# A change to a kernel

A Trainium2 kernel in raw Bass. Each change is traced through the code before it is run; then its result is given, and at the end why.

## The inputs

From the reference program:

~~~python
kernel_name = 'mk_xattn_seq_d1_seqx_r4_1e631f'
~~~

The reference program's inputs, by name, type and shape:

~~~text
x: float32 [32, 256, 256]
ctx_768: float32 [32, 256, 192]
L0_xattn_ln1_g: float32 [256]
L0_xattn_ln1_b: float32 [256]
L0_xattn_ln2_g: float32 [256]
L0_xattn_ln2_b: float32 [256]
L0_xattn_ln3_g: float32 [256]
L0_xattn_ln3_b: float32 [256]
L0_xattn_sa_wq: float32 [256, 1024]
L0_xattn_sa_wk: float32 [256, 1024]
L0_xattn_sa_wv: float32 [256, 1024]
L0_xattn_sa_wo: float32 [1024, 256]
L0_xattn_sa_bo: float32 [256]
L0_xattn_ca_wq: float32 [256, 1024]
L0_xattn_ca_wk: float32 [192, 1024]
L0_xattn_ca_wv: float32 [192, 1024]
L0_xattn_ca_wo: float32 [1024, 256]
L0_xattn_ca_bo: float32 [256]
L0_xattn_ff_w1: float32 [256, 2048]
L0_xattn_ff_b1: float32 [2048]
L0_xattn_ff_w2: float32 [1024, 256]
L0_xattn_ff_b2: float32 [256]
~~~

## The kernel

This version passes the check below. Parts that the changes do not touch are left out, as marked.

~~~python
from contextlib import ExitStack
from concourse import mybir
F32 = mybir.dt.float32
F32R = mybir.dt.float32r
ALU = mybir.AluOpType
ACT = mybir.ActivationFunctionType
AX_X = mybir.AxisListType.X
P = 128
D = 256
DK = D // P
S = 256
IT = S // P
H = 16
DH = 64
# ... lines 15 to 24 stand in the diff
DFF = 4 * D
FT = DFF // P
WCOLS = 2048
# ... lines 28 to 42 stand in the diff
            return self.total - self._size(DRAIN)
        return self.before_loop
# ... lines 45 to 76 stand in the diff
    if not (isinstance(value, int) and value <= 0):
        eng.wait_ge(sem, value)
def over_batches(eng, batches, iteration, unroll=1):
# ... lines 80 to 86 left out
def block_kernel(nc, x, ctx, ln1_g, ln1_b, ln2_g, ln2_b, ln3_g, ln3_b, sa_wq, sa_wk, sa_wv, sa_wo, sa_bo,
                 ca_wq, ca_wk, ca_wv, ca_wo, ca_bo, ff_w1, ff_b1, ff_w2, ff_b2, out):
    B = x.shape[0]
    DC = ctx.shape[2]
    stack = ExitStack()
    with stack:
        def sb(name, shape, dt=F32):
            return stack.enter_context(nc.sbuf_tensor(name, shape, dt))
        def psum(name, shape):
            return stack.enter_context(nc.psum_tensor(name, shape, F32))
        def sem(name):
            return stack.enter_context(nc.semaphore(name))
        x_sa = nc.dram_tensor("x_sa_dram", (B, S, D), F32).ap()
        x_ca = nc.dram_tensor("x_ca_dram", (B, S, D), F32).ap()
        s_ps = psum("s_ps", [P, 2, 2, IT * S])
        pt_ps = psum("pt_ps", [P, 2, 2 * S])
        unit_ps = psum("unit_ps", [P, 2, 2 * S])
# ... lines 104 to 111 stand in the diff
        neg_half = sb("neg_half", [P, IT])
        eps = sb("eps", [P, IT])
        x_ln = sb("x_ln", [P, IT, D])
        x_n = sb("x_n", [P, IT, D])
        ctx_in = sb("ctx_in", [P, IT, DK * P])
        x_res = sb("x_res", [P, IT, D])
        x_rb = sb("x_rb", [P, IT, D])
        x_out = sb("x_out", [P, IT, D])
        bn = sb("bn", [P, IT, 6])
# ... lines 121 to 135 stand in the diff
        a_lo = sb("a_lo", [P, PAIRS, S], F32R)
        gate = sb("gate", [P, 2, S])
        PARAMS = 16 * 8
        const_ready = sem("const_ready")
        ident_zero = sem("ident_zero")
        norm_ld = sem("norm_ld")
        param_ld = sem("param_ld")
# ... lines 143 to 145 left out
        class NormSemaphores:
            def __init__(self, name):
                self.x_ld = sem(f"{name}_x_ld")
                self.res_ld = sem(f"{name}_res_ld")
# ... lines 150 to 161 stand in the diff
                super().__init__(name)
                self.norm, self.x_in, self.x_to, self.weights, self.w0, self.before = norm, x_in, x_to, weights, w0, before
# ... lines 164 to 170 stand in the diff
                self.v_full = sem(f"{name}_v_full")
                self.s_full = sem(f"{name}_s_full")
                self.max_done = sem(f"{name}_max_done")
                self.exp_done = sem(f"{name}_exp_done")
                self.inv_done = sem(f"{name}_inv_done")
                self.norm_done = sem(f"{name}_norm_done")
                self.pt_full = sem(f"{name}_pt_full")
                self.pt_left = sem(f"{name}_pt_left")
                self.pt_right = sem(f"{name}_pt_right")
                self.o_full = sem(f"{name}_o_full")
                self.a_hi_done = sem(f"{name}_a_hi_done")
                self.wo_full = sem(f"{name}_wo_full")
                self.unit_done = sem(f"{name}_unit_done")
        class FeedForwardPass(NormSemaphores):
# ... lines 185 to 191 stand in the diff
                self.u_hi = sem(f"{name}_u_hi")
                self.u_lo = sem(f"{name}_u_lo")
                self.w2_full = sem(f"{name}_w2_full")
                self.y_done = sem(f"{name}_y_done")
        sa = AttentionPass("sa", 0, x, x_sa, False, [(sa_wq, SCALE), (sa_wk, 1.0), (sa_wv, 1.0), (sa_wo, 1.0)], 0, None)
        ca = AttentionPass("ca", 1, x_sa, x_ca, True, [(ca_wq, SCALE), (ca_wk, 1.0), (ca_wv, 1.0), (ca_wo, 1.0)], 4, sa)
        ff = FeedForwardPass("ff", 2, x_ca)
        passes = (sa, ca)
        after = {sa: ca, ca: ff}
        w1_v = ff_w1.rearrange("(k p) n -> p k n", p=P)
        staged = [(w, scale, slot) for ph in passes for slot, (w, scale) in enumerate(ph.weights)]
        staged += [(w1_v[:, 0, :], 1.0, 0), (w1_v[:, 1, :], 1.0, 1), (ff_w2, 1.0, 2)]
        assert DC - P == P // 2
        def w_pieces(n):
# ... lines 206 to 208 left out
            if w.shape[0] == DC:
                last = slice(DA, 2 * DA)
                return [(w[0:P, :], slice(0, P), slice(0, DA)), (w[P:, :], LEFT, last), (w[P:, :], RIGHT, last)]
# ... lines 212 to 225 stand in the diff
            return (ph, t + 1) if "nxt" in parts and not (parts == FILL and ph is not sa) else None
        def tiles(a):
            return a.rearrange("(i p) d -> p i d", p=P)
        def f32(a):
            return a.bitcast(F32)
        block = stack.enter_context(nc.Block())
        @block.sync
        def _(sp):
# ... lines 234 to 248 left out
            def attention(ph):
                def iteration(t, parts, _parity):
# ... lines 251 to 257 left out
                    if "prv" in parts:
                        sp.wait_ge(ph.unit_done, ph.units.through(t, ("wo", 1, 1), parts))
                        sp.dma_start(tiles(ph.x_to[t - 1]), x_out[:]).then_inc(ph.stored, 16)
                        sp.wait_ge(ph.stored, 16 * t)
                    if "cur" in parts:
                        at_least(sp, ph.xrb_done, t)
# ... lines 264 to 271 stand in the diff
                load_weight(n)
            load_norm(1, ln2_g, ln2_b, param_ld)
            load_norm(2, ln3_g, ln3_b, param_ld)
            sp.dma_start(b1_col[:], ff_b1.rearrange("(k p) -> p k", p=P),
                         allow_slow_non_contiguous=True).then_inc(param_ld, 16)
# ... lines 277 to 293 left out
        def _(pe):
            def three(a_hi, a_lo, b_hi, b_lo):
                return [(a_hi, b_hi), (a_hi, b_lo), (a_lo, b_hi)]
            def product(dst, terms, start=True, stop=True):
                for n, (a, b) in enumerate(terms):
                    last = nc.tensor.matmul(dst, a, b, start=start and n == 0, stop=stop and n == len(terms) - 1)
                return last
            def attention(ph):
# ... lines 302 to 308 stand in the diff
                        for n, (q, k) in enumerate(((qk_hi, qk_hi), (qk_hi, qk_lo), (qk_lo, qk_hi))):
                            for hd, part in enumerate((LEFT, RIGHT)):
                                last = nc.tensor.matmul(s_ps[:, m % 2, hd, it * S:(it + 1) * S], q[part, r, 0, rows],
                                                        k[part, r, 1, :], start=n == 0, stop=n == 2)
                    last.then_inc(ph.s_full, 1)
                def transpose_probs(t, m):
                    g = t * PAIRS + m
                    pe.wait_ge(ph.norm_done, g + 1)
                    at_least(pe, ph.pt_left, g)
                    at_least(pe, ph.pt_right, g)
                    for hd in range(2):
# ... lines 320 to 340 stand in the diff
                        m = unit[1]
                        if parts == FILL and m == 0:
                            pe.wait_ge(w_done, ph.w0 + 2)
                        cols = slice(m * P, (m + 1) * P)
                        product(bank[:, 0:S], projection(0, cols, 0, slice(0, S)))
# ... lines 346 to 352 stand in the diff
                                [term for m in range(half * HALF, (half + 1) * HALF)
# ... lines 354 to 366 stand in the diff
                        if parts == FILL and jt == 0:
                            pe.wait_ge(w_done, ph.w0 + 3)
                        rows = slice(jt * P, (jt + 1) * P)
                        cols = slice(c * HALF * P, (c + 1) * HALF * P)
                        product(bank, [(h, w) for w, h in projection(2, cols, ph.kv, rows)]).then_inc(ph.v_full, 1)
                    else:
# ... lines 373 to 378 left out
                        src = (x_n, ctx_in)[side]
                        for n, k in enumerate(chunks):
                            for it in range(IT):
                                last = nc.tensor.transpose(bank[:, n * S + it * P:n * S + (it + 1) * P],
                                                           src[:, it, k * P:(k + 1) * P], ident[:])
                        last.then_inc(ph.x_full, 1)
# ... lines 385 to 403 stand in the diff
                        pe.wait_ge(w_done, ph.w0 + 4)
                over_batches(pe, B, iteration)
# ... lines 406 to 419 left out
            def down(b, m):
# ... lines 421 to 423 left out
                for it, bank in enumerate((unit_ps[:, 0, :], unit_ps[:, 1, :])):
# ... lines 425 to 428 left out
                    if m == FT - 1:
                        last.then_inc(ff.w2_full, 1)
            def iteration(t, parts, parity):
                if parts == START:
                    pe.wait_ge(w_done, len(staged) - 1)
# ... lines 434 to 441 stand in the diff
                                                           x_n[:, it, k * P:(k + 1) * P], ident[:])
                        last.then_inc(ff.x_full, 1)
# ... lines 444 to 451 left out
        def _(act):
            def split_weight(n):
                act.wait_ge(stage_ld[n % STAGES], 16 * sum(len(w_pieces(k)) for k in range(n % STAGES, n + 1, STAGES)))
                _, scale, slot = staged[n]
                nc.scalar.activation(w_hi[:, slot, :], w_stage[:, n % STAGES, :], ACT.Copy, scale=scale).then_inc(w_hi_done, 1)
            def attention(ph):
                def split_probs(t, m):
                    act.wait_ge(ph.pt_full, t * PAIRS + m + 1)
                    nc.scalar.copy(pT[:, m % 2, 0, :], pt_ps[:, 0, :]).then_inc(ph.pt_left, 1)
# ... lines 461 to 469 stand in the diff
                    bank = unit_ps[:, ph.units.bank(unit, parts), :]
                    if unit[0] == "qk":
                        act.wait_ge(ph.qk_full, b * PAIRS + unit[1] + 1)
# ... lines 473 to 512 stand in the diff
            act.wait_ge(param_ld, PARAMS)
            def gelu(t, m):
                g = t * FT + m
                act.wait_ge(ff.p_full, g + 1)
                at_least(act, ff.hid_done, g - 1)
                nc.scalar.activation(gate[:, m % 2, :], s_ps[:, m % 4 // 2, m % 2, S:2 * S], ACT.Gelu,
                                     bias=b1_col[:, FT + m:FT + m + 1]).then_inc(ff.gate_done, 1)
# ... lines 520 to 522 left out
            def iteration(t, parts, parity):
                for m in range(FT):
                    if "cur" in parts:
                        gelu(t, m)
                        if m:
# ... lines 528 to 538 stand in the diff
            def split_weight(n):
                dve.wait_ge(w_hi_done, n + 1)
                _, scale, slot = staged[n]
                nc.vector.scalar_tensor_tensor(w_lo[:, slot, :], w_stage[:, n % STAGES, :], scale, f32(w_hi[:, slot, :]),
                                               ALU.mult, ALU.subtract).then_inc(w_done, 1)
            def norm_statistics(ph, b):
                dve.wait_ge(ph.x_ld, 16 * (b + 1))
# ... lines 546 to 580 stand in the diff
                    if unit[0] == "qk":
                        r = unit[1] % RING
                        dve.wait_ge(ph.qk_hi, b * PAIRS + unit[1] + 1)
# ... lines 584 to 592 stand in the diff
                        op = nc.vector.tensor_copy(v_f[:, jt, c * PAIRS:(c + 1) * PAIRS, :], bank.rearrange("p (h d) -> p h d", d=DH))
# ... lines 594 to 601 stand in the diff
                            op = nc.vector.tensor_tensor(dst[rows, side, k, :], bank[rows, n * S:(n + 1) * S],
                                                         f32(hT_hi[rows, side, k, :]), ALU.subtract)
                    else:
                        _, half, it = unit
                        dve.wait_ge(ph.wo_full, 4 * b + 2 * half + it + 1)
                        if half == 0:
                            dve.wait_ge(ph.xrb_done, b + 1)
                            op = nc.vector.tensor_tensor(x_out[:, it, :], bank[:, 0:D], x_rb[:, it, :], ALU.add)
                        else:
                            dve.wait_ge(ph.unit_done, ph.units.through(t, ("wo", 0, it), parts))
# ... lines 612 to 652 stand in the diff
            def gated(t, m):
                g = t * FT + m
                dve.wait_ge(ff.gate_done, g + 1)
# ... lines 656 to 658 left out
            def iteration(t, parts, parity):
                for m in range(FT):
# ... lines 661 to 667 left out
                    if m == 1 and "prv" in parts:
                        dve.wait_ge(ff.xrb_done, t)
                        for it, bank in enumerate((unit_ps[:, 0, :], unit_ps[:, 1, :])):
                            dve.wait_ge(ff.w2_full, IT * (t - 1) + it + 1)
                            nc.vector.tensor_tensor(x_out[:, it, :], bank[:, 0:D], x_rb[:, it, :], ALU.add).then_inc(ff.y_done, 1)
                    if m == 2 and nxt:
# ... lines 674 to 685 stand in the diff
            nc.gpsimd.memset(neg_half[:], -0.5).then_inc(const_ready, 1)
            nc.gpsimd.memset(eps[:], EPS).then_inc(const_ready, 1)
            nc.gpsimd.memset(ident[:], 0.0).then_inc(ident_zero, 1)
# ... lines 689 to 697 left out
            def residual(ph, b, bias):
                pool.wait_ge(ph.res_ld, 16 * (b + 1))
                nc.gpsimd.tensor_tensor(x_rb[:], x_res[:], out_bias[:, bias:bias + 1, :].broadcast_to([P, IT, D]),
                                        ALU.add).then_inc(ph.xrb_done, 1)
# ... lines 702 to 720 stand in the diff
            def hidden_lo(t, m):
                pool.wait_ge(ff.u_hi, t * FT + m + 1)
                nc.gpsimd.tensor_tensor(a_lo[:, m, :], hid[:, m % 2, :], f32(a_hi[:, m, :]), ALU.subtract).then_inc(ff.u_lo, 1)
# ... lines 724 to 751 left out
~~~

## The check

Each version is built for the chip and then run in the instruction-level simulator with its race detector on. The run must end, and the outputs must be finite and agree with the reference within bounds. A version can fail by a data race, a semaphore race, a deadlock, NaN or inf, wrong values, a read of memory that it has not written, or a refusal by the build. The simulator fills memory that was never written with NaN and refuses most reads of bytes that still belong to an earlier tile.

## Change 1, to the kernel above

~~~diff
--- before.py
+++ after.py
@@ -15,10 +15,8 @@
 DA = H * DH
 PAIRS = H // 2
 HALF = PAIRS // 2
-LEAD = 2
+STEPS = PAIRS // 2
 RING = 4
-T_LAG, O_LAG = 2, 3
-X_STEP = PAIRS - LEAD
 STAGES = 4
 EPS = 1e-5
 SCALE = DH ** -0.5
@@ -28,15 +26,15 @@
 FILL, START, STEADY, LAST, DRAIN = ("nxt",), ("cur", "nxt"), ("prv", "cur", "nxt"), ("prv", "cur"), ("prv",)
 LEFT, RIGHT = slice(0, DH), slice(DH, 2 * DH)
 class Units:
-    def __init__(self, x_units, batches):
-        self.order = [unit for m in range(PAIRS) for unit in units_of(m, x_units)]
+    def __init__(self, batches):
+        self.order = [unit for n in range(STEPS) for group in units_of(n) for unit in group]
         self.batches = batches
         self.before_loop = self._size(FILL) + self._size(START)
         self.total = self.before_loop + (batches - 2) * len(self.order) + self._size(LAST) + self._size(DRAIN)
         assert len(self.order) % 2 == 0
     def _size(self, parts):
         return sum(part in parts for _, part in self.order)
-    def _ahead(self, t, parts):
+    def _ahead(self, parts):
         if parts in (FILL, START):
             return self._size(FILL) if parts == START else 0
         if parts == DRAIN:
@@ -45,32 +43,28 @@
     def _place(self, unit, parts):
         return [u for u, part in self.order if part in parts].index(unit)
     def through(self, t, unit, parts):
-        n = self._ahead(t, parts) + self._place(unit, parts) + 1
+        n = self._ahead(parts) + self._place(unit, parts) + 1
         return (t - 1) * len(self.order) + n if parts in (STEADY, LAST) else n
     def ahead(self, t, parts):
-        n = self._ahead(t, parts)
+        n = self._ahead(parts)
         return (t - 1) * len(self.order) + n if parts in (STEADY, LAST) else n
-    def through_qk(self, t, m, parts):
-        if m >= LEAD:
-            return self.through(t, ("qk", m), parts)
+    def through_qk(self, t, n, parts):
+        if n:
+            return self.through(t, ("qk", 2 * n + 1), parts)
         before = [u for u, part in self.order if part in (FILL if parts == START else STEADY)]
-        return self.ahead(t, parts) - (len(before) - before.index(("qk", m)) - 1)
+        return self.ahead(t, parts) - (len(before) - before.index(("qk", 1)) - 1)
     def bank(self, unit, parts):
-        return (self._ahead(None, parts) + self._place(unit, parts)) % 2
-def units_of(m, x_units):
-    other = [(("v", 0, 1), "cur"), (("wo", 0, 0), "prv"), (("wo", 0, 1), "prv"), (("v", 1, 0), "cur"),
-             (("v", 1, 1), "cur"), (("wo", 1, 0), "prv"), (("wo", 1, 1), "prv"), (("v", 0, 0), "nxt")][m]
-    qk = (("qk", m + LEAD), "cur") if m < PAIRS - LEAD else (("qk", m + LEAD - PAIRS), "nxt")
-    o = (("o", m - O_LAG), "cur") if m >= O_LAG else (("o", m - O_LAG + PAIRS), "prv")
-    return [(("x", i), "nxt") for i in range(x_units if m == X_STEP else 0)] + [other, qk, o]
-def units_around(m, x_units, in_x_step):
-    ahead, before = in_x_step if m == X_STEP else (0, 3) if m == X_STEP - 1 else (0, 2)
-    units = units_of(m, x_units)
-    return units[:ahead], units[ahead:ahead + before], units[ahead + before:]
-def pair_behind(t, m, lag, parts):
-    if m >= lag:
-        return (t, m - lag) if "cur" in parts else None
-    return (t - 1, m - lag + PAIRS) if "prv" in parts else None
+        return (self._ahead(parts) + self._place(unit, parts)) % 2
+def units_of(n):
+    return (([(("qk", 2), "cur")], [(("qk", 3), "cur"), (("wo", 0, 0), "prv")], [(("wo", 0, 1), "prv"), (("o", 3), "prv")]),
+           ([(("qk", 4), "cur")], [(("qk", 5), "cur"), (("v", 1, 0), "cur")], [(("v", 1, 1), "cur"), (("o", 0), "cur")]),
+           ([(("qk", 6), "cur")], [(("qk", 7), "cur"), (("wo", 1, 0), "prv"), (("x", 0), "nxt")],
+            [(("wo", 1, 1), "prv"), (("x", 1), "nxt"), (("o", 1), "cur")]),
+           ([(("qk", 0), "nxt")], [(("qk", 1), "nxt"), (("v", 0, 0), "nxt")], [(("v", 0, 1), "nxt"), (("o", 2), "cur")]))[n]
+def step_behind(t, n, parts):
+    if n:
+        return (t, n - 1) if "cur" in parts else None
+    return (t - 1, STEPS - 1) if "prv" in parts else None
 def batch_of(t, part):
     return t - 1 if part == "prv" else t if part == "cur" else t + 1
 def at_least(eng, sem, value):
@@ -104,8 +98,8 @@
         w_hi = sb("w_hi", [P, 4, WCOLS], F32R)
         w_lo = sb("w_lo", [P, 4, WCOLS], F32R)
         w_stage = sb("w_stage", [P, STAGES, WCOLS])
-        ln_gain = sb("ln_gain", [P, 3, D])
-        ln_bias = sb("ln_bias", [P, 3, D])
+        ln_gain = sb("ln_gain", [P, 3, DK])
+        ln_bias = sb("ln_bias", [P, 3, DK])
         b1_col = sb("b1_col", [P, 2 * FT])
         out_bias = sb("out_bias", [P, 3, D])
         ident = sb("ident", [P, P])
@@ -121,15 +115,16 @@
         mean_var = sb("mean_var", [P, IT, 2])
         var_eps = sb("var_eps", [P, IT])
         rstd = sb("rstd", [P, IT])
+        hT = sb("hT", [P, DK, S])
         hT_hi = sb("hT_hi", [P, 2, DK, S], F32R)
         hT_lo = sb("hT_lo", [P, 2, DK, S], F32R)
         qk_hi = sb("qk_hi", [P, RING, 2, S], F32R)
         qk_lo = sb("qk_lo", [P, RING, 2, S], F32R)
         v_f = sb("v_f", [P, IT, H, DH])
-        probs = sb("probs", [P, 2, 2 * IT, S])
-        neg_max = sb("neg_max", [P, 2, 2 * IT])
-        row_sum = sb("row_sum", [P, 2, 2 * IT])
-        row_inv = sb("row_inv", [P, 2, 2 * IT])
+        probs = sb("probs", [P, RING, 2 * IT, S])
+        neg_max = sb("neg_max", [P, RING, 2 * IT])
+        row_sum = sb("row_sum", [P, RING, 2 * IT])
+        row_inv = sb("row_inv", [P, RING, 2 * IT])
         pT = sb("pT", [P, 2, 2, 2 * S])
         hid = sb("hid", [P, 2, S])
         a_hi = sb("a_hi", [P, PAIRS, S], F32R)
@@ -150,12 +145,12 @@
                 self.stored = sem(f"{name}_stored")
                 self.bn_done = sem(f"{name}_bn_done")
                 self.stats_done = sem(f"{name}_stats_done")
-                self.scaled = sem(f"{name}_scaled")
                 self.eps_done = sem(f"{name}_eps_done")
                 self.rstd_ready = sem(f"{name}_rstd_ready")
                 self.ln_done = sem(f"{name}_ln_done")
                 self.x_full = sem(f"{name}_x_full")
                 self.x_hi = sem(f"{name}_x_hi")
+                self.x_lo = sem(f"{name}_x_lo")
                 self.xrb_done = sem(f"{name}_xrb_done")
         class AttentionPass(NormSemaphores):
             def __init__(self, name, norm, x_in, x_to, has_ctx, weights, w0, before):
@@ -164,7 +159,8 @@
                 self.has_ctx = has_ctx
                 self.kv = 1 if has_ctx else 0
                 self.x_parts = [(0, range(DK)), (1, range(DK))] if has_ctx else [(0, range(k, k + 1)) for k in range(DK)]
-                self.units = Units(len(self.x_parts), B)
+                self.h_parts = sum(side == 0 for side, _ in self.x_parts)
+                self.units = Units(B)
                 self.ctx_ld = sem(f"{name}_ctx_ld")
                 self.qk_full = sem(f"{name}_qk_full")
                 self.qk_hi = sem(f"{name}_qk_hi")
@@ -185,7 +181,7 @@
             def __init__(self, name, norm, x_in):
                 super().__init__(name)
                 self.norm, self.x_in, self.has_ctx = norm, x_in, False
-                self.x_lo = sem(f"{name}_x_lo")
+                self.h_done = sem(f"{name}_h_done")
                 self.p_full = sem(f"{name}_p_full")
                 self.gate_done = sem(f"{name}_gate_done")
                 self.hid_done = sem(f"{name}_hid_done")
@@ -212,14 +208,13 @@
             return [(w.rearrange("(k p) n -> p k n", p=P), slice(0, P), slice(0, WCOLS))]
         def weights_after(ph):
             return range(ph.w0 + 4, min(ph.w0 + 8, len(staged)))
-        def splits(ph, m, parts):
-            place = {(FILL, X_STEP): [2], (START, 1): [3]}
-            if not ph.before:
-                place |= {(FILL, X_STEP - 1): [0], (FILL, X_STEP): [1, 2]}
-            return [ph.w0 + n for n in place.get((parts, m), [])]
-        def splits_after(ph, m, parts):
-            place = {(DRAIN, 0): 0, (DRAIN, O_LAG): 1}.get((parts, m))
-            return [] if place is None else [weights_after(ph)[place]]
+        def splits(ph, n, parts):
+            place = {(START, 1): [3]} if ph.before else {(FILL, 3): [2], (START, 1): [3]}
+            return [ph.w0 + k for k in place.get((parts, n), [])]
+        def splits_before(ph, n, parts):
+            return [ph.w0, ph.w0 + 1] if (parts, n) == (FILL, STEPS - 1) and not ph.before else []
+        def splits_after(ph, n, parts):
+            return [weights_after(ph)[n]] if parts == DRAIN and n < 3 else []
         def next_norm(ph, t, parts):
             if parts == LAST and ph in after:
                 return after[ph], 0
@@ -264,8 +259,8 @@
                         sp.dma_start(x_res[:], tiles(ph.x_in[t])).then_inc(ph.res_ld, 16)
                 over_batches(sp, B, iteration)
             def load_norm(i, g, b, landed):
-                sp.dma_start(ln_gain[:, i, :], g.unsqueeze(0).broadcast_to([P, D])).then_inc(landed, 16)
-                sp.dma_start(ln_bias[:, i, :], b.unsqueeze(0).broadcast_to([P, D])).then_inc(landed, 16)
+                sp.dma_start(ln_gain[:, i, :], g.rearrange("(k p) -> p k", p=P), allow_slow_non_contiguous=True).then_inc(landed, 16)
+                sp.dma_start(ln_bias[:, i, :], b.rearrange("(k p) -> p k", p=P), allow_slow_non_contiguous=True).then_inc(landed, 16)
             load_inputs(sa, 0)
             load_norm(0, ln1_g, ln1_b, norm_ld)
             for n in range(4):
@@ -302,7 +297,8 @@
                 def scores(t, m, parts):
                     g = t * PAIRS + m
                     r = m % RING
-                    pe.wait_ge(ph.unit_done, ph.units.through_qk(t, m, parts))
+                    if m % 2 == 0:
+                        pe.wait_ge(ph.unit_done, ph.units.through_qk(t, m // 2, parts))
                     at_least(pe, ph.exp_done, g - 1)
                     for it in range(IT):
                         rows = slice(it * P, (it + 1) * P)
@@ -320,21 +316,23 @@
                         for jt in range(IT):
                             for it in range(IT):
                                 last = nc.tensor.transpose(pt_ps[:, hd, jt * S + it * P:jt * S + (it + 1) * P],
-                                                           probs[:, m % 2, hd * IT + it, jt * P:(jt + 1) * P], ident[:])
+                                                           probs[:, m % RING, hd * IT + it, jt * P:(jt + 1) * P], ident[:])
                     last.then_inc(ph.pt_full, 1)
                 def projection(slot, cols, side, tokens):
                     terms = []
                     for k in range(DK):
                         w = slice(k * DA + cols.start, k * DA + cols.stop)
                         if side == 1 and k == DK - 1:
-                            terms += [(w_hi[:, slot, w], hT_hi[:, side, k, tokens]), (w_lo[LEFT, slot, w], hT_hi[LEFT, side, k, tokens])]
+                            terms += [(w_hi[:, slot, w], hT_hi[:, side, k, tokens]), (w_lo[:, slot, w], hT_hi[:, side, k, tokens])]
                         else:
                             terms += three(w_hi[:, slot, w], w_lo[:, slot, w], hT_hi[:, side, k, tokens], hT_lo[:, side, k, tokens])
                     return terms
                 def run_unit(t, parts, unit, part):
                     b = batch_of(t, part)
                     if unit[0] in ("qk", "v") and part == "nxt":
-                        pe.wait_ge(ph.unit_done, ph.units.through(t, ("x", len(ph.x_parts) - 1), parts))
+                        pe.wait_ge(ph.x_lo, ph.h_parts * (b + 1))
+                        if ph.has_ctx:
+                            pe.wait_ge(ph.unit_done, ph.units.through(t, ("x", 1), parts))
                     bank = unit_ps[:, ph.units.bank(unit, parts), :]
                     at_least(pe, ph.unit_done, ph.units.through(t, unit, parts) - 2)
                     if unit[0] == "qk":
@@ -346,7 +344,7 @@
                         product(bank[:, S:2 * S], projection(1, cols, ph.kv, slice(0, S))).then_inc(ph.qk_full, 1)
                     elif unit[0] == "wo":
                         _, half, it = unit
-                        heads_done = ph.units.through(t, ("o", PAIRS - 1), parts) if half else ph.units.ahead(t, parts)
+                        heads_done = ph.units.through(t, ("o", STEPS - 1), parts) if half else ph.units.ahead(t, parts)
                         pe.wait_ge(ph.unit_done, heads_done)
                         rows = slice(it * P, (it + 1) * P)
                         product(bank[:, 0:D],
@@ -354,13 +352,15 @@
                                  for term in three(a_hi[:, m, rows], a_lo[:, m, rows], w_hi[:, 3, m * D:(m + 1) * D],
                                                    w_lo[:, 3, m * D:(m + 1) * D])]).then_inc(ph.wo_full, 1)
                     elif unit[0] == "o":
-                        m = unit[1]
-                        pe.wait_ge(ph.pt_left, b * PAIRS + m + 1)
-                        pe.wait_ge(ph.pt_right, b * PAIRS + m + 1)
-                        for jt in range(IT):
-                            for hd, part in enumerate((LEFT, RIGHT)):
-                                last = nc.tensor.matmul(bank[part, 0:S], v_f[:, jt, 2 * m + hd, :],
-                                                        pT[:, m % 2, hd, jt * S:(jt + 1) * S], start=jt == 0, stop=jt == IT - 1)
+                        n = unit[1]
+                        pe.wait_ge(ph.pt_left, b * PAIRS + 2 * n + 2)
+                        pe.wait_ge(ph.pt_right, b * PAIRS + 2 * n + 2)
+                        for m in (2 * n, 2 * n + 1):
+                            cols = slice(m % 2 * S, (m % 2 + 1) * S)
+                            for jt in range(IT):
+                                for hd, part in enumerate((LEFT, RIGHT)):
+                                    last = nc.tensor.matmul(bank[part, cols], v_f[:, jt, 2 * m + hd, :],
+                                                            pT[:, m % 2, hd, jt * S:(jt + 1) * S], start=jt == 0, stop=jt == IT - 1)
                         last.then_inc(ph.o_full, 1)
                     elif unit[0] == "v":
                         _, c, jt = unit
@@ -385,19 +385,23 @@
                 def iteration(t, parts, _parity):
                     if parts == FILL and ph.before:
                         pe.wait_ge(ph.before.unit_done, ph.before.units.total)
-                    for m in range(PAIRS):
-                        ahead, before, behind = units_around(m, len(ph.x_parts), in_x_step=(1, 2))
-                        for unit in ahead:
+                    for n in range(STEPS):
+                        first, between, after_both = units_of(n)
+                        if "cur" in parts:
+                            scores(t, 2 * n, parts)
+                            scores(t, 2 * n + 1, parts)
+                        for unit in first:
                             if unit[1] in parts:
                                 run_unit(t, parts, *unit)
-                        if "cur" in parts:
-                            scores(t, m, parts)
-                        for unit in before:
+                        behind = step_behind(t, n, parts)
+                        if behind:
+                            transpose_probs(behind[0], 2 * behind[1])
+                        for unit in between:
                             if unit[1] in parts:
                                 run_unit(t, parts, *unit)
-                        if pair := pair_behind(t, m, T_LAG, parts):
-                            transpose_probs(*pair)
-                        for unit in behind:
+                        if behind:
+                            transpose_probs(behind[0], 2 * behind[1] + 1)
+                        for unit in after_both:
                             if unit[1] in parts:
                                 run_unit(t, parts, *unit)
                     if parts == START:
@@ -434,8 +438,9 @@
                 for m in range(FT):
                     if "cur" in parts:
                         hidden(t, m, parity)
-                    if m == FT - 2 and "nxt" in parts:
+                    if m == FT - 3 and "nxt" in parts:
                         pe.wait_ge(ff.ln_done, t + 2)
+                        at_least(pe, ff.h_done, t + 1)
                         for k in range(DK):
                             for it in range(IT):
                                 last = nc.tensor.transpose(pt_ps[:, 0, k * S + it * P:k * S + (it + 1) * P],
@@ -461,9 +466,9 @@
                 def exponentials(t, m):
                     act.wait_ge(ph.max_done, t * PAIRS + m + 1)
                     for r in range(2 * IT):
-                        op = nc.scalar.activation(probs[:, m % 2, r, :], s_ps[:, m % 2, r // IT, r % IT * S:(r % IT + 1) * S],
-                                                  ACT.Exp, bias=neg_max[:, m % 2, r:r + 1],
-                                                  accum_out=row_sum[:, m % 2, r:r + 1])
+                        op = nc.scalar.activation(probs[:, m % RING, r, :], s_ps[:, m % 2, r // IT, r % IT * S:(r % IT + 1) * S],
+                                                  ACT.Exp, bias=neg_max[:, m % RING, r:r + 1],
+                                                  accum_out=row_sum[:, m % RING, r:r + 1])
                     op.then_inc(ph.exp_done, 1)
                 def split_unit(t, parts, unit, part):
                     b = batch_of(t, part)
@@ -473,40 +478,50 @@
                         nc.scalar.copy(qk_hi[:, unit[1] % RING, :, :],
                                        bank.rearrange("p (a s) -> p a s", a=2)).then_inc(ph.qk_hi, 1)
                     elif unit[0] == "o":
-                        act.wait_ge(ph.o_full, b * PAIRS + unit[1] + 1)
-                        nc.scalar.copy(a_hi[:, unit[1], :], bank[:, 0:S]).then_inc(ph.a_hi_done, 1)
+                        n = unit[1]
+                        act.wait_ge(ph.o_full, b * STEPS + n + 1)
+                        nc.scalar.copy(a_hi[:, 2 * n:2 * n + 2, :], bank.rearrange("p (m s) -> p m s", s=S)).then_inc(ph.a_hi_done, 1)
                     elif unit[0] == "x":
                         i = unit[1]
                         side, chunks = ph.x_parts[i]
-                        act.wait_ge(ph.x_full, len(ph.x_parts) * b + i + 1)
-                        nc.scalar.copy(hT_hi[:, side, chunks.start:chunks.stop, :],
-                                       bank[:, 0:len(chunks) * S].rearrange("p (k s) -> p k s", s=S)).then_inc(ph.x_hi, 1)
+                        if side == 1:
+                            act.wait_ge(ph.x_full, len(ph.x_parts) * b + i + 1)
+                            src = bank[:, 0:len(chunks) * S].rearrange("p (k s) -> p k s", s=S)
+                        else:
+                            act.wait_ge(ph.unit_done, ph.units.through(t, unit, parts))
+                            src = hT[:, chunks.start:chunks.stop, :]
+                        nc.scalar.copy(hT_hi[:, side, chunks.start:chunks.stop, :], src).then_inc(ph.x_hi, 1)
                 def iteration(t, parts, _parity):
-                    for m in range(PAIRS):
-                        ahead, before, behind = units_around(m, len(ph.x_parts), in_x_step=(2, 1))
-                        for i, unit in enumerate(ahead):
+                    for n in range(STEPS):
+                        first, between, after_both = units_of(n)
+                        for k in splits_before(ph, n, parts):
+                            split_weight(k)
+                        if "cur" in parts:
+                            exponentials(t, 2 * n)
+                        for unit in first:
                             if unit[1] in parts:
                                 split_unit(t, parts, *unit)
-                            if i == 0 and (pair := pair_behind(t, m - 1, T_LAG, parts)):
-                                split_probs(*pair)
-                        if pair := pair_behind(t, m, 1, parts):
-                            exponentials(*pair)
-                        for i, unit in enumerate(before):
+                        behind = step_behind(t, n, parts)
+                        if behind:
+                            split_probs(behind[0], 2 * behind[1])
+                        for k in splits(ph, n, parts):
+                            split_weight(k)
+                        if between[0][1] in parts:
+                            split_unit(t, parts, *between[0])
+                        if "cur" in parts:
+                            exponentials(t, 2 * n + 1)
+                        for unit in between[1:]:
                             if unit[1] in parts:
                                 split_unit(t, parts, *unit)
-                        if m != X_STEP - 1 and (pair := pair_behind(t, m, T_LAG, parts)):
-                            split_probs(*pair)
-                        for n in splits(ph, m, parts):
-                            if n == ph.w0 + 3 and ph.before:
-                                act.wait_ge(ph.before.unit_done, ph.before.units.total)
-                            split_weight(n)
-                        for unit in behind:
+                        if behind:
+                            split_probs(behind[0], 2 * behind[1] + 1)
+                        for unit in after_both:
                             if unit[1] in parts:
                                 split_unit(t, parts, *unit)
-                        for n in splits_after(ph, m, parts):
-                            if m == 0:
+                        for k in splits_after(ph, n, parts):
+                            if n == 0:
                                 act.wait_ge(ph.unit_done, ph.units.through(B - 1, ("qk", PAIRS - 1), LAST))
-                            split_weight(n)
+                            split_weight(k)
                 over_batches(act, B, iteration)
             for ph in passes:
                 attention(ph)
@@ -528,11 +543,9 @@
                             hidden_hi(t, m - 1)
                         if m == FT - 1:
                             hidden_hi(t, m)
-                    if m == FT - 2 and "nxt" in parts:
-                        act.wait_ge(ff.x_full, t + 2)
-                        nc.scalar.copy(hT_hi[:, 1 - parity, :, :], pt_ps[:, 0, :].rearrange("p (k s) -> p k s", s=S)).then_inc(ff.x_hi, 1)
-                        if parts == FILL:
-                            split_weight(len(staged) - 1)
+                    if m == FT - 3 and "nxt" in parts:
+                        act.wait_ge(ff.h_done, t + 2)
+                        nc.scalar.copy(hT_hi[:, 1 - parity, :, :], hT[:]).then_inc(ff.x_hi, 1)
             over_batches(act, B, iteration, unroll=2)
         @block.vector
         def _(dve):
@@ -546,35 +559,38 @@
                 for it in range(IT):
                     op = nc.vector.bn_stats(bn[:, it, :], x_ln[:, it, :])
                 op.then_inc(ph.bn_done, 1)
-            def norm_moments(ph, b, first=False):
+            def norm_moments(ph, b):
                 for it in range(IT):
                     op = nc.vector.bn_aggr(mean_var[:, it, :], bn[:, it, :])
                 op.then_inc(ph.stats_done, 1)
-                if first:
-                    dve.wait_ge(norm_ld, 16 * 2)
+            def normalise(ph, b):
                 dve.wait_ge(ph.stats_done, b + 1)
-                for it in range(IT):
-                    op = nc.vector.scalar_tensor_tensor(x_n[:, it, :], x_ln[:, it, :], mean_var[:, it, 0:1], ln_gain[:, ph.norm, :],
-                                                        ALU.subtract, ALU.mult)
-                op.then_inc(ph.scaled, 1)
-            def normalise(ph, b):
-                dve.wait_ge(ph.scaled, b + 1)
                 dve.wait_ge(ph.rstd_ready, b + 1)
                 for it in range(IT):
-                    op = nc.vector.scalar_tensor_tensor(x_n[:, it, :], x_n[:, it, :], rstd[:, it:it + 1], ln_bias[:, ph.norm, :],
-                                                        ALU.mult, ALU.add)
+                    op = nc.vector.tensor_scalar(x_n[:, it, :], x_ln[:, it, :], mean_var[:, it, 0:1], rstd[:, it:it + 1],
+                                                 ALU.subtract, ALU.mult)
                 op.then_inc(ph.ln_done, 1)
+            def scale_shift(ph, k, src):
+                return nc.vector.tensor_scalar(hT[:, k, :], src, ln_gain[:, ph.norm, k:k + 1], ln_bias[:, ph.norm, k:k + 1],
+                                               ALU.mult, ALU.add)
             def attention(ph):
                 def maxima(t, m):
                     dve.wait_ge(ph.s_full, t * PAIRS + m + 1)
-                    nc.vector.tensor_reduce(neg_max[:, m % 2, :], s_ps[:, m % 2, :, :].rearrange("p h (i j) -> p (h i) j", j=S),
+                    nc.vector.tensor_reduce(neg_max[:, m % RING, :], s_ps[:, m % 2, :, :].rearrange("p h (i j) -> p (h i) j", j=S),
                                             AX_X, ALU.max, negate=True).then_inc(ph.max_done, 1)
                 def invert_sums(t, m):
                     dve.wait_ge(ph.exp_done, t * PAIRS + m + 1)
-                    nc.vector.reciprocal(row_inv[:, m % 2, :], row_sum[:, m % 2, :]).then_inc(ph.inv_done, 1)
+                    nc.vector.reciprocal(row_inv[:, m % RING, :], row_sum[:, m % RING, :]).then_inc(ph.inv_done, 1)
                 def split_probs(t, m):
                     dve.wait_ge(ph.pt_full, t * PAIRS + m + 1)
                     nc.vector.tensor_copy(pT[:, m % 2, 1, :], pt_ps[:, 1, :]).then_inc(ph.pt_right, 1)
+                def remainders(b):
+                    for i, (side, chunks) in enumerate(ph.x_parts):
+                        if side == 0:
+                            k = slice(chunks.start, chunks.stop)
+                            dve.wait_ge(ph.x_hi, len(ph.x_parts) * b + i + 1)
+                            nc.vector.tensor_tensor(hT_lo[:, 0, k, :], hT[:, k, :], f32(hT_hi[:, 0, k, :]),
+                                                    ALU.subtract).then_inc(ph.x_lo, 1)
                 def finish_unit(t, parts, unit, part):
                     b = batch_of(t, part)
                     bank = unit_ps[:, ph.units.bank(unit, parts), :]
@@ -584,9 +600,10 @@
                         op = nc.vector.tensor_tensor(qk_lo[:, r, :, :], bank.rearrange("p (a s) -> p a s", a=2),
                                                      f32(qk_hi[:, r, :, :]), ALU.subtract)
                     elif unit[0] == "o":
-                        g = b * PAIRS + unit[1]
-                        dve.wait_ge(ph.a_hi_done, g + 1)
-                        op = nc.vector.tensor_tensor(a_lo[:, unit[1], :], bank[:, 0:S], f32(a_hi[:, unit[1], :]), ALU.subtract)
+                        n = unit[1]
+                        dve.wait_ge(ph.a_hi_done, b * STEPS + n + 1)
+                        op = nc.vector.tensor_tensor(a_lo[:, 2 * n:2 * n + 2, :], bank.rearrange("p (m s) -> p m s", s=S),
+                                                     f32(a_hi[:, 2 * n:2 * n + 2, :]), ALU.subtract)
                     elif unit[0] == "v":
                         _, c, jt = unit
                         dve.wait_ge(ph.v_full, 4 * b + 2 * c + jt + 1)
@@ -594,8 +611,14 @@
                     elif unit[0] == "x":
                         i = unit[1]
                         side, chunks = ph.x_parts[i]
-                        dve.wait_ge(ph.x_hi, len(ph.x_parts) * b + i + 1)
+                        if side == 1:
+                            dve.wait_ge(ph.x_hi, len(ph.x_parts) * b + i + 1)
+                        else:
+                            dve.wait_ge(ph.x_full, len(ph.x_parts) * b + i + 1)
                         for n, k in enumerate(chunks):
+                            if side == 0:
+                                op = scale_shift(ph, k, bank[:, n * S:(n + 1) * S])
+                                continue
                             half = side == 1 and k == DK - 1
                             rows = RIGHT if half else slice(0, P)
                             dst = hT_hi if half else hT_lo
@@ -612,41 +635,50 @@
                             op = nc.vector.tensor_tensor(x_out[:, it, :], bank[:, 0:D], x_out[:, it, :], ALU.add)
                     op.then_inc(ph.unit_done, 1)
                 def iteration(t, parts, _parity):
+                    if parts == FILL and not ph.before:
+                        dve.wait_ge(norm_ld, 16 * 2)
                     if parts == START and not ph.before:
                         dve.wait_ge(param_ld, PARAMS)
                     norm = next_norm(ph, t, parts)
-                    for m in range(PAIRS):
-                        ahead, before, behind = units_around(m, len(ph.x_parts), in_x_step=(2, 1))
-                        for i, unit in enumerate(ahead):
-                            if unit[1] in parts:
-                                finish_unit(t, parts, *unit)
-                            if i == 0 and (pair := pair_behind(t, m - 1, T_LAG, parts)):
-                                split_probs(*pair)
-                        if m == 2 and norm:
+                    for n in range(STEPS):
+                        first, between, after_both = units_of(n)
+                        for k in splits_before(ph, n, parts):
+                            split_weight(k)
+                        if n == 1 and norm:
                             dve.wait_ge(norm[0].bn_done, norm[1] + 1)
                         if "cur" in parts:
-                            maxima(t, m)
-                        if pair := pair_behind(t, m, 1, parts):
-                            invert_sums(*pair)
-                        for i, unit in enumerate(before):
+                            maxima(t, 2 * n)
+                            maxima(t, 2 * n + 1)
+                        if n == 1 and norm:
+                            norm_moments(*norm)
+                        for unit in first:
                             if unit[1] in parts:
                                 finish_unit(t, parts, *unit)
-                            if i == 0 and norm:
-                                if m == 1:
-                                    norm_statistics(*norm)
-                                if m == 2:
-                                    norm_moments(*norm, first=parts == FILL)
-                                if m == X_STEP - 1:
-                                    normalise(*norm)
-                        if m != X_STEP - 1 and (pair := pair_behind(t, m, T_LAG, parts)):
-                            split_probs(*pair)
-                        for n in splits(ph, m, parts):
-                            split_weight(n)
-                        for unit in behind:
+                        behind = step_behind(t, n, parts)
+                        if behind:
+                            split_probs(behind[0], 2 * behind[1])
+                        if "cur" in parts:
+                            invert_sums(t, 2 * n)
+                        for k in splits(ph, n, parts):
+                            split_weight(k)
+                        for unit in between:
                             if unit[1] in parts:
                                 finish_unit(t, parts, *unit)
-                        for n in splits_after(ph, m, parts):
-                            split_weight(n)
+                        if "cur" in parts:
+                            invert_sums(t, 2 * n + 1)
+                        if behind:
+                            split_probs(behind[0], 2 * behind[1] + 1)
+                        if n == 0 and norm:
+                            norm_statistics(*norm)
+                        if n == 1 and norm:
+                            normalise(*norm)
+                        for unit in after_both:
+                            if unit[1] in parts:
+                                finish_unit(t, parts, *unit)
+                                if unit[0][0] == "x":
+                                    remainders(t + 1)
+                        for k in splits_after(ph, n, parts):
+                            split_weight(k)
                 over_batches(dve, B, iteration)
             for ph in passes:
                 attention(ph)
@@ -674,12 +706,15 @@
                         norm_statistics(ff, t + 1)
                     if m == 4 and nxt:
                         normalise(ff, t + 1)
+                    if m == FT - 3 and "nxt" in parts:
+                        dve.wait_ge(ff.x_full, t + 2)
+                        for k in range(DK):
+                            op = scale_shift(ff, k, pt_ps[:, 0, k * S:(k + 1) * S])
+                        op.then_inc(ff.h_done, 1)
                     if m == FT - 2 and "nxt" in parts:
                         dve.wait_ge(ff.x_hi, t + 2)
-                        nc.vector.tensor_tensor(hT_lo[:, 1 - parity, :, :], pt_ps[:, 0, :].rearrange("p (k s) -> p k s", s=S),
-                                                f32(hT_hi[:, 1 - parity, :, :]), ALU.subtract).then_inc(ff.x_lo, 1)
-                        if parts == FILL:
-                            split_weight(len(staged) - 1)
+                        nc.vector.tensor_tensor(hT_lo[:, 1 - parity, :, :], hT[:], f32(hT_hi[:, 1 - parity, :, :]),
+                                                ALU.subtract).then_inc(ff.x_lo, 1)
             over_batches(dve, B, iteration, unroll=2)
         @block.gpsimd
         def _(pool):
@@ -702,19 +737,21 @@
             def attention(ph):
                 def normalise(t, m):
                     pool.wait_ge(ph.inv_done, t * PAIRS + m + 1)
-                    nc.gpsimd.tensor_tensor(probs[:, m % 2, :, :], probs[:, m % 2, :, :],
-                                            row_inv[:, m % 2, :].unsqueeze(2).broadcast_to([P, 2 * IT, S]),
+                    nc.gpsimd.tensor_tensor(probs[:, m % RING, :, :], probs[:, m % RING, :, :],
+                                            row_inv[:, m % RING, :].unsqueeze(2).broadcast_to([P, 2 * IT, S]),
                                             ALU.mult).then_inc(ph.norm_done, 1)
                 def iteration(t, parts, _parity):
-                    for m in range(PAIRS):
-                        if pair := pair_behind(t, m, 1, parts):
-                            normalise(*pair)
-                        if m == 0 and parts == START and not ph.before:
-                            pool.wait_ge(param_ld, PARAMS)
-                        if m == 0 and "prv" in parts:
+                    norm = next_norm(ph, t, parts)
+                    if parts == START and not ph.before:
+                        pool.wait_ge(param_ld, PARAMS)
+                    for n in range(STEPS):
+                        if "prv" in parts and n == 0:
                             residual(ph, t - 1, ph.norm)
-                        if m == 2 and (norm := next_norm(ph, t, parts)):
+                        if n == 1 and norm:
                             deviation(*norm)
+                        if "cur" in parts:
+                            normalise(t, 2 * n)
+                            normalise(t, 2 * n + 1)
                 over_batches(pool, B, iteration)
             for ph in passes:
                 attention(ph)
~~~

### Trace

1. The hunks, in order.
- Constants: `LEAD`, `T_LAG`, `O_LAG` and `X_STEP` go; `STEPS` = 4.
- `Units`/`units_of`/`step_behind`: a batch becomes four steps of two pairs, with new unit order, counts and banks.
- `ln_gain`/`ln_bias` become [P,3,2]; new `hT`; `probs`, `neg_max`, `row_sum`, `row_inv` go to 4 slots.
- Semaphores: `scaled` goes, `x_lo` moves to the base class, `h_done` is new, and `h_parts` is added.
- Weight splits move (`splits`, `splits_before`, `splits_after`).
- SP: column-wise norm loads.
- PE: scores in twos, `o` on two pairs, `w_lo` on all rows, ff transposes at FT-3.
- ACT, DVE, Pool: new step bodies; gain and bias are applied after the transpose.

2. Counts. The order is qk2 qk3 wo00 wo01 o3 | qk4 qk5 v10 v11 o0 | qk6 qk7 wo10 x0 wo11 x1 o1 | qk0 qk1 v00 v01 o2, 22 units, even. FILL has 6, START 17, LAST 16, DRAIN 5, so `before_loop` = 23. STEADY t=1 starts at 23 and t=2 at 45, so bank parity holds. DRAIN starts at 23+22(B-2)+16, where LAST ends. DVE walks first, between, after_both, the same order as PE. `through_qk(n=0)` at START gives 6-(6-3-1)=4, which is qk1's count. In STEADY three units follow qk1: 22-18-1=3. Closed.

3. Does the single wait for even m cover both pairs? At step n it names qk(2n+1), which comes after qk(2n). Ring slot reuse: step n writes qk(2n+2) where qk(2n-2) lay. `scores` of 2n-2 precedes on PE, and the Trainium skill's tensor-engine page says matmuls complete in program order, so `qk_full` covers it.

4. `s_ps`: `scores(2n+1)` waits `exp_done` for pair 2n-1, which ran in step n-1. DVE's two leading maxima need only those scores. ACT `exponentials(2n)` waits `max_done`. DVE `invert_sums(2n)` follows the maxima, and ACT issued that exp first. No cycle.

5. Four-slot rings. exp(2n) overwrites `probs` of pair 2n-4. That pair's transpose belongs to step n-1, and ACT's `split_probs` there waited `pt_full`. `row_inv` is read by Pool; DVE's `split_probs(2n-4)` waited `pt_full`, which follows `norm_done`. `row_sum`: ACT's `max_done` wait follows the older reciprocal on DVE. `neg_max`: DVE waited the older `exp_done`. Across sa to ca, slots 2 and 3 hold pairs 6 and 7, consumed in DRAIN. Closed.

6. `pT` still has two slots. Does `split_probs(2n-2)` overwrite a slot that `o` still reads? At step n the last `o` is o(n-2), handled at the end of step n-1. ACT waited `o_full` and DVE waited `a_hi_done` after it. Closed. `o` waits `pt_left` and `pt_right` for 8b+2n+2, both pairs.

7. `o` puts two pairs into one bank. Pair 2n runs jt=0 start, then jt=1; then pair 2n+1 starts on columns S:2S. The start clears flags over the bank and quadrants, not data, as the Trainium skill's PSUM page says. The first group is already complete, so no sum is lost. The bank holds 512 fp32. ACT's copy and DVE's subtraction are ordered by `a_hi_done`.

8. `v_f` and `a_hi`. v00/v01 rewrite heads 0-7 in step 3; their readers o0 and o1 ran in steps 1 and 2. v10/v11 rewrite heads 8-15 in step 1, after o2 and o3. o2 in step 3 reads heads 8-11 with v11 long finished. wo half 0 reads pairs 0-3 at the next step 0, before o0 rewrites them. Half 1 waits through o3, and o2 cur comes a step later. Closed.

9. New buffer `hT`. DVE `scale_shift` waits `x_full`, writes `hT` and increments `unit_done`. ACT waits `through(x)`, copies to `hT_hi` and increments `x_hi`. `remainders` waits `x_hi`, writes `hT_lo` and increments `x_lo`. So DVE's own read-after-write goes through semaphores. Rewriting `hT` a batch later follows `remainders`, which already waited for ACT's read. PE waits `x_lo` at `h_parts*(b+1)`: sa 2, ca 1 for batch 0. ca also waits x1's `unit_done`, covering side 1.

10. Could `remainders` hang? In after_both, DVE finishes x1 first, and ACT's x1 needs only that. For ca, DVE's x1 waits `x_hi` 2b+2, given by ACT after `x_full`; ACT's x0 needed only DVE's x0, in between. `hT_hi`'s rewrite follows the x transpose on PE, which comes after qk7 and v11. No cycle.

11. Norm. `normalise` reads `x_ln`, `mean_var` and `rstd` after `stats_done` and `rstd_ready`, and `ln_done` follows. The SP wait before reloading `x_ln` is in left-out lines; it is not guessed at, though those lines cannot name the deleted `scaled` if they are unchanged. Pool's `deviation` at step 1 comes after pairs 0 and 1 only, and DVE gives moments before waiting for `rstd_ready`. `x_n` was read by transposes whose `x_full` DVE awaited. The algebra is the same: (x-mean)*rstd, transposed, then gain and bias per partition.

12. Norm parameters. Two loads reach `norm_ld` 32, which DVE awaits at sa FILL. The others count 2*2+1+3 = 8, matching `PARAMS`, awaited at START. The rearrangement puts g[k*128+p] at [p,k], as `scale_shift` indexes it. Each `tensor_scalar` has one tensor input and two fp32 [P,1] scalars, legal from PSUM.

13. `w_lo[:, slot, w]` on side 1: `w_pieces` loads both halves of the last columns and `split_weight` writes every row, so the RIGHT rows are written. RIGHT of `hT_hi` holds the remainder, so the added term is lo*lo, which belongs to the product.

14. Weights. sa FILL n=3 splits 0 and 1 before qk0, and 2 before v00. START n=1 splits 3. DRAIN splits 4, 5, 6. ca START splits 7, and ca DRAIN splits 8, 9, 10. The order is ascending on both engines. Slots 0-2 in DRAIN are guarded by the wait for qk7 in LAST; the last v units are earlier. The removed wait before slot 3's rewrite (weight 7): ACT already passed ca FILL's x units, whose transposes follow PE's wait for `before.units.total`. Covered. Weight 6 or 10 sits after wo11 in DRAIN, so a late load would not hold that unit. The positions of the loads are left out.

15. ff. At m=5 PE transposes into `pt_ps[:,0]` after `ln_done` and `h_done` t+1; DVE waits `x_full` and gives `h_done`. ACT waits it after gelu(5) and hidden_hi(4), then gives `x_hi`; DVE at m=6 writes `hT_lo`. The visible items form no cycle. `pt_ps` from ca is free because o3 waited `pt_left`. The bodies of `hidden` and `down` are partly left out.

16. Space: `probs` +8192 B, `hT` +2048, small ones +96, norms -6096, net +4240. All printed SBUF tensors add to about 194448 B against about 208 KiB. Fits. PSUM stays at 8 banks.

17. Weighing. Nothing found fails. The riskiest new access is `hT`, written and re-read on DVE with ACT between; `dve.wait_ge(ph.x_hi, len(ph.x_parts) * b + i + 1)` closes it. The next is the dropped wait before slot 3, closed through ca's FILL. Remaining risk lies in the left-out SP and ff lines. A pass is forecast.

Verdict before the run: it passes the check (chance of passing: 86 in 100).

### Result

The version passed the check. It also gave the right result on a Trainium2 chip.

## Why change 1 passed

A near version deadlocked:

~~~text
DeadlockException: Deadlock detected!
simulate(): machine quiescent with 43 timeline(s) still parked — deadlock:
  core 0 I-304: parked on SemWait { wait: SyncWait { sync_type: semaphore, id: 109, ant_name: Some("w_done"), wait_mode: sem_ge_imm, wait_value: Some(3), wait_reg: None }, receive_overhead_ns: 29 }
  core 0 I-3811: parked on SemWait { wait: SyncWait { sync_type: semaphore, id: 127, ant_name: Some("sa_max_done"), wait_mode: sem_ge_imm, wait_value: Some(1), wait_reg: None }, receive_overhead_ns: 8 }
[cut]
~~~

From that version to this one (the hunks that bear on the fault; 5 others are left out):

~~~diff
--- before.py
+++ after.py
@@ -654,4 +660,6 @@
                         if "cur" in parts:
                             invert_sums(t, 2 * n)
+                        for k in splits(ph, n, parts):
+                            split_weight(k)
                         for unit in between:
                             if unit[1] in parts:
@@ -661,6 +669,4 @@
                         if behind:
                             split_probs(behind[0], 2 * behind[1] + 1)
-                        for k in splits(ph, n, parts):
-                            split_weight(k)
                         if n == 0 and norm:
                             norm_statistics(*norm)
~~~

The tightest place is the first sa FILL pass, step n = 3, where weight 2 must be split before the first value projection. PE's `("v", 0, 0)` there has jt 0 and runs `pe.wait_ge(w_done, ph.w0 + 3)`, value 3 for sa. The third `w_done` increment comes from DVE's `split_weight(2)`. DVE's `finish_unit` for that unit waits `v_full` 1, which only PE's product gives.

In this version DVE runs `for k in splits(ph, n, parts): split_weight(k)` before `for unit in between:`, so the increment comes first.

The near version had that loop after the `between` units and the second `split_probs`. DVE then waited for `v_full`, PE for `w_done` 3, and neither moved. The message shows I-304 parked on `w_done` with `wait_value: Some(3)`. ACT's `split_unit` has no `v` branch, so ACT could run on to START's first exponential, which agrees with I-3811 parked on `sa_max_done` 1. The DVE wait on `v_full` is likely; the printed part of the message is cut before it. The deciding rule comes from the code: DVE's program is in order, and its own later increment is what PE needs first.

The trace in hindsight. The forecast was right. Step 14 decided the case with "FILL n=3 splits 0 and 1 before qk0, and 2 before v00", though it quoted neither the `w_done` wait nor DVE's `v_full` wait, and step 17 ranked `hT` as the riskiest access instead. The recounts agree: 22 units, 6/17/16/5 per part, +4240 B, 194448 B, 8 PSUM banks. Steps 11, 14, 15 and 17 left doubts on unprinted SP load lines and the ff bodies; the pass settles them for the checker, and the separate chip run gave the right result.

To carry over. When work that one engine does is moved among units which that same engine also finishes, find each consumer's wait on that work and check that the increment comes before the engine's own wait on that consumer, starting with the first fill pass.
